# A change to a kernel

A Trainium2 kernel in raw Bass. Each change is traced through the code before it is run; then its result is given, and at the end why.

## The inputs

From the reference program:

~~~python
kernel_name = 'mk_vit_tower_d1_tok_img768_r4_afa6cb'
~~~

The reference program's inputs, by name, type and shape:

~~~text
x: float32 [8, 3, 128, 128]
L0_tok_ln_gamma: float32 [3840]
L0_tok_ln_beta: float32 [3840]
L0_tok_w: float32 [3840, 192]
L0_tok_b: float32 [192]
L0_attn_qkv_w: float32 [576, 192]
L0_attn_qkv_b: float32 [576]
L0_attn_out_w: float32 [192, 192]
L0_attn_out_b: float32 [192]
L0_ffn_router_w: float32 [8, 192]
L0_ffn_w1: float32 [8, 192, 768]
L0_ffn_b1: float32 [8, 768]
L0_ffn_w2: float32 [8, 768, 192]
L0_ffn_b2: float32 [8, 192]
~~~

## The kernel

This version passes the check below. Parts that the changes do not touch are left out, as marked.

~~~python
from contextlib import ExitStack
import concourse.bass as bass
from concourse import mybir
F32 = mybir.dt.float32
F32R = mybir.dt.float32r
U32 = mybir.dt.uint32
ALU = mybir.AluOpType
ACT = mybir.ActivationFunctionType
AX_X = mybir.AxisListType.X
P = 128
PATCH = 16
LN_EPS = 1e-5
# ... lines 13 to 15 left out
def vit_tower(nc, x, tok_gamma, tok_beta, tok_w, tok_b, qkv_w, qkv_b, out_w, out_b,
              router_w, w1, b1, w2, b2, out):
    B, C, IMG, _ = x.shape
    D = tok_w.shape[1]
    E, _, F = w1.shape
    GRID = IMG // PATCH
    S = GRID * GRID
    T = B * S
    TT = T // P
# ... lines 25 to 28 left out
    QR = PATCH // 2
    REM = D - P
    FC = F // P
    SPAN = 3 * D + D + E
# ... lines 33 to 35 left out
    NX = 8
# ... lines 37 to 39 left out
    PARTS = 2
    assert (D, HD, S, T, E, F) == (192, 16, 64, 512, 8, 768)
    with ExitStack() as ctx:
        def sb(name, shape, dt=F32):
            return ctx.enter_context(nc.sbuf_tensor(name, shape, dt))
        def sem(name):
            return ctx.enter_context(nc.semaphore(name))
        ps = ctx.enter_context(nc.psum_tensor("ps", [P, 8, 512], F32))
# ... lines 48 to 68 left out
        iota_e = sb("iota_e", [P, E])
# ... lines 70 to 84 left out
        xh = big_r[:, 0:NX * T].rearrange("p (k t) -> p k t", k=NX)
        xl = big_r[:, NX * T:].rearrange("p (k t) -> p k t", k=NX)
        sq = sb("sq", [P, 3, 2, T])
        halo = sb("halo", [P, 4 * T])
        x_halo = halo[:, 0:2 * T].rearrange("p (k t) -> p k t", k=2)
        sq_halo = halo[:, 2 * T:].rearrange("p (k t) -> p k t", k=2)
# ... lines 91 to 107 left out
        wraw = raw[0:WROWS, :].rearrange("p (n d) -> p n d", n=9)
        wat = sb("wat", [P, 3, SPAN], F32R)
        b1raw = sb("b1raw", [E * FC, P])
        b1t = sb("b1t", [P, E * FC])
        bqk = sb("bqk", [P, 4])
        bias_v = sb("bias_v", [P, 2])
        const_row = sb("const_row", [P, D])
        bn = sb("bn", [P, 2, TT, 6])
        mv = sb("mv", [P, 2, TT, 2])
        ve = sb("ve", [P, 2, TT])
        rs = sb("rs", [P, 2, TT])
        norm = sb("norm", [P, TT * 2 * P])
        n1 = n2 = norm[:, :].rearrange("p (t n) -> p t n", t=TT)
        tiles = [a.rearrange("p (w q x) -> p w q x", w=GRID, q=QR)
                 for a in (stage0[:, 0:TT * 2 * P], stage0[:, TT * 2 * P:2 * TT * 2 * P], norm[:, :])]
        nt = sb("nt", [P, 4, T], F32R)
        G, TG = 2, 2 * P
# ... lines 125 to 131 stand in the diff
        qt = sq[:, 0, :, :]
        kbd_a = sq[:, 1, 1, :].rearrange("p (i g k) -> p i g k", i=G, g=8)
        near_t = sq[:, 1, 0, :].rearrange("p (g t) -> p g t", g=G)
        sq_part = sq[:, 2, 1, :]
        b2_rows = sq[:, 0:2].rearrange("p a b t -> p (a b t)")[:, 0:E * D]
        kbd_b = sq[:, 2, 0, 0:B * 4 * NK].rearrange("p (i g k) -> p i g k", i=G, g=4)
        NS = NK + 2
        sc = sb("sc", [P, TT, HEADS, NS])
        pr = sb("pr", [P, TT, HEADS, NS])
        mx = sb("mx", [P, TT, HEADS])
        den = sb("den", [P, TT, HEADS])
        rden = sb("rden", [P, TT, HEADS])
        ao = merge[:, 0:TT * 2 * P].rearrange("p (t n) -> p t n", t=TT)
        aot = big_r[:, 0:4 * T].rearrange("p (k t) -> p k t", k=4)
        h2 = merge[:, TT * 2 * P:TT * (2 * P + D)].rearrange("p (t n) -> p t n", t=TT)
        acc = h2
        n2t = big_r[:, 4 * T:8 * T].rearrange("p (k t) -> p k t", k=4)
# ... lines 149 to 152 left out
        lg = sb("lg", [P, TT, E])
# ... lines 154 to 156 left out
        oh = sb("oh", [P, 2, TT, E])
        gs = sb("gs", [P, 4, TT])
        gates = sb("gates", [P, TT, E])
        lgt = halo[0:E, T:2 * T]
        d_gb, d_halo_w, d_tokb, d_rows, d_small, d_bqk, d_out = (
            sem(n) for n in ("d_gb", "d_halo_w", "d_tokb", "d_rows", "d_small", "d_bqk", "d_out"))
        d_img = [sem(f"d_img{c}") for c in range(C)]
        d_wsh = [[sem(f"d_wsh{half}_{s}") for s in range(SHIFTS)] for half in range(2)]
        d_stage = [sem("d_stage0"), sem("d_stage1")]
        s_first_cols = sem("s_first_cols")
        d_prev = [sem(f"d_prev{t}") for t in range(TT)]
        c_edge, c_pick, c_halo0, c_gath0, c_pool, c_band, c_shiftm, c_ones, c_mask, c_euler = (
            sem(n) for n in ("c_edge", "c_pick", "c_halo0", "c_gath0", "c_pool", "c_band", "c_shiftm", "c_ones",
                             "c_mask", "c_euler"))
        s_gbps, s_gb0, s_gb, s_picked, s_m, s_mw, s_gather = (
            sem(n) for n in ("s_gbps", "s_gb0", "s_gb", "s_picked", "s_m", "s_mw", "s_gather"))
        s_tile = [sem(f"s_tile{c}") for c in range(C)]
        s_xt, s_xhi, s_xlo, s_xsq = (sem(n) for n in ("s_xt", "s_xhi", "s_xlo", "s_xsq"))
# ... lines 175 to 182 stand in the diff
        s_t1, s_t2, s_h = (sem(n) for n in ("s_t1", "s_t2", "s_h"))
        s_bn, s_mv, s_ve, s_rs, s_n, s_ndup = (sem(n) for n in ("s_bn", "s_mv", "s_ve", "s_rs", "s_n", "s_ndup"))
        s_nt, s_nhi, s_nlo = (sem(n) for n in ("s_nt", "s_nhi", "s_nlo"))
        s_qt, s_qtsb, s_kt, s_kbd = (sem(n) for n in ("s_qt", "s_qtsb", "s_kt", "s_kbd"))
        s_vps, s_vbd, s_tok, s_vtok = (sem(n) for n in ("s_vps", "s_vbd", "s_tok", "s_vtok"))
        s_mask, s_maskx, s_prod, s_nearps, s_nearsb, s_sps, s_mx, s_sub, s_exp, s_rden = (
            sem(n) for n in ("s_mask", "s_maskx", "s_prod", "s_nearps", "s_nearsb", "s_sps", "s_mx", "s_sub", "s_exp", "s_rden"))
        s_ptps, s_pt, s_pv, s_nvp, s_nv, s_pvn, s_ao, s_aodup = (
            sem(n) for n in ("s_ptps", "s_pt", "s_pv", "s_nvp", "s_nv", "s_pvn", "s_ao", "s_aodup"))
        s_vbias, s_row, s_hrow, s_at, s_ahi, s_alo, s_op, s_h2 = (
            sem(n) for n in ("s_vbias", "s_row", "s_hrow", "s_at", "s_ahi", "s_alo", "s_op", "s_h2"))
        s_n2t, s_n2hi, s_n2lo = (sem(n) for n in ("s_n2t", "s_n2hi", "s_n2lo"))
        s_rl, s_rlsb, s_rt, s_gsub, s_gexp, s_gtop, s_gidx, s_gate = (
            sem(n) for n in ("s_rl", "s_rlsb", "s_rt", "s_gsub", "s_gexp", "s_gtop", "s_gidx", "s_gate"))
        d_b2, s_b2add = (sem(n) for n in ("d_b2", "s_b2add"))
        s_mm1, s_gelu, s_ghi, s_glo, s_mm2 = (sem(n) for n in ("s_mm1", "s_gelu", "s_ghi", "s_glo", "s_mm2"))
        s_w1hi, s_w2hi, s_w1m, s_w1lo, s_w2lo = (
            sem(n) for n in ("s_w1hi", "s_w2hi", "s_w1m", "s_w1lo", "s_w2lo"))
        s_evl, s_acc, s_dve = (sem(n) for n in ("s_evl", "s_acc", "s_dve"))
        block = ctx.enter_context(nc.Block())
        XB = [1, 2, 3, 4, 5, 6]
        HB = [1, 2, 3, 4]
        WB = [5, 0, 0, 5]
        EMB0, SQB, UB, BETAB = 1, 6, 0, 7
        NTB, QB, KB, VB, VRB, NB, SB = (6, 5), (2, 4), (1, 3), (6, 5), (1, 6, 3, 5), (2, 4), (0, 7)
# ... lines 208 to 214 stand in the diff
        MERGES = [(0, c, s) for s in range(SHIFTS) for c in (0, 1)]
        MERGES += [(0, 2, s) for s in range(SHIFTS)]
        MERGES += [(1, c, s) for s in range(1, SHIFTS) for c in (0, 1)]
        MERGES += ["halo 0", (1, 2, 1), "halo 1", (1, 2, 2), (1, 2, 3), (1, 2, 4)]
        def merged(half, c, s=SHIFTS - 1):
            return MERGES.index((half, c, s)) + 1
        WGROUPS = [(0, 0, 4, 0), (1, 0, 4, 0), (0, 4, 4, 384), (1, 4, 4, 384)]
        XGROUPS = 2 * C
        OFF = [0, 1, -1, PATCH, -PATCH]
        HEADS_OF = (slice(4, HEADS), slice(0, 4))
        ROWS_OF = (slice(0, P), slice(REM, P))
        LOCAL = (slice(0, 8), slice(4, 8))
        def pieces(first, last):
            cut = first + (last - first) // 16 * 16
            return [(first, cut)] + [(cut, last)] * (cut < last)
        def loads_of(half, s):
            lo = half * P + OFF[s]
# ... lines 232 to 244 left out
        def split_low(pool, e, slot):
            split_low_w1(pool, e, slot)
            split_low_w2(pool, e, slot)
        def split_low_w1(pool, e, slot, ready=0):
            st, ws = staged[slot], wsplit[slot]
            pool.wait_ge(s_w1hi, e * 2 + 1)
            nc.gpsimd.tensor_tensor(ws[:, W1L:W1L + F], st[:, 0:F], ws[:, W1H:W1H + F].bitcast(F32),
                                    ALU.subtract).then_inc(s_w1m, 1)
# ... lines 253 to 256 left out
            nc.gpsimd.tensor_tensor(ws[REM:P, W1R:W1R + F], st[REM:P, F:2 * F],
                                    ws[REM:P, W1R:W1R + F].bitcast(F32), ALU.subtract).then_inc(s_w1lo, 1)
            pool.wait_ge(s_w1lo, e + 1)
        def split_low_w2(pool, e, slot):
            st, ws = staged[slot], wsplit[slot]
            pool.wait_ge(s_w1lo, e + 1)
            pool.wait_ge(s_w2hi, e * 2 + 2)
            w2v = ws[:, W2S:].rearrange("p (c n) -> p c n", c=FC)
            nc.gpsimd.tensor_tensor(w2v[:, :, 0:D], st[:, 2 * F:].rearrange("p (c n) -> p c n", c=FC),
                                    w2v[:, :, D:].bitcast(F32), ALU.subtract).then_inc(s_w2lo, 1)
        def copy(o, a):
            return nc.scalar.activation(o, a, ACT.Copy)
        def split_high(slot, part):
            st, ws = staged[slot], wsplit[slot]
            if part < 2:
                to = (W1H, W1R)[part]
                copy(ws[:, to:to + F], st[:, part * F:(part + 1) * F]).then_inc(s_w1hi, 1)
            else:
                c = slice((part - 2) * FC // 2, (part - 1) * FC // 2)
                copy(ws[:, W2S:].rearrange("p (c n) -> p c n", c=FC)[:, c, D:],
                     st[:, 2 * F:].rearrange("p (c n) -> p c n", c=FC)[:, c]).then_inc(s_w2hi, 1)
        def small_dmas(sp):
# ... lines 279 to 282 left out
            sp.dma_start(wraw[0:E, 8, 0:D], router_w).then_inc(d_small, 16)
            sp.dma_start(b1raw[:], b1.rearrange("e (c p) -> (e c) p", p=P)).then_inc(d_small, 16)
            sp.dma_start(outb_row[:], every(out_b)).then_inc(d_rows, 16)
            for n, (o, r, m) in enumerate(((0, 0, P), (P, 0, REM), (D + REM, 0, P), (D, REM, REM))):
                sp.dma_start(bqk[r:r + m, n:n + 1], qkv_b[o:o + m].unsqueeze(1),
                             allow_slow_non_contiguous=True).then_inc(d_bqk, 16)
            for rows, n, o in ((slice(0, P), 0, 2 * D), (slice(0, REM), 1, 2 * D + P), (slice(REM, P), 1, 2 * D + P)):
                sp.dma_start(bias_v[rows, n:n + 1], qkv_b[o:o + rows.stop - rows.start].unsqueeze(1),
# ... lines 291 to 309 left out
        def load_expert(sp, e, slot):
# ... lines 311 to 313 left out
            for half in range(2):
                sp.dma_start(st[half * REM:half * REM + REM, F:2 * F],
# ... lines 316 to 320 left out
        def _(sp):
            wv = tok_w.rearrange("(p k) e -> p (k e)", k=SHIFTS * C)
            for c in range(C):
                for part in range(PARTS):
                    rows = QR // PARTS
                    sp.dma_start(early[:, (c * PARTS + part) * rows * IMG:(c * PARTS + part + 1) * rows * IMG],
                                 x[:, c].rearrange("b (r p q) w -> p r b (q w)", p=PARTS, q=rows)[part])\
# ... lines 328 to 356 left out
            sp.wait_ge(s_sps, G)
            sp.dma_start(b2_rows, b2.rearrange("e d -> (e d)").unsqueeze(0).broadcast_to([P, E * D])).then_inc(d_b2, 16)
            with sp.Fori(1, E // 2) as i:
# ... lines 360 to 363 left out
            for t in range(TT):
                sp.wait_ge(s_acc, E * TT + t + 1)
# ... lines 366 to 369 left out
        def _(pool):
# ... lines 371 to 446 left out
                                         base=0, pattern=[[-1, 2], [-8, 16]], channel_multiplier=1))
            then(nc.gpsimd.affine_select(out=near[:, 1], in_=near[:, 1], compare_op=ALU.not_equal, fill=NEG,
                                         base=0, pattern=[[-S, 16]], channel_multiplier=1))
            for e in range(E):
                nc.gpsimd.memset(iota_e[:, e:e + 1], float(e)).then_inc(c_mask, 1)
            pool.wait_ge(s_wlo, 2 * C + 1)
            pool.wait_ge(s_beta, 1)
            nc.gpsimd.memset(vv[0:1, :, 1], 0.0).then_inc(s_first_cols, 1)
            nc.gpsimd.memset(qk_prod[:, :, 1, :, 0:1], 0.0).then_inc(s_first_cols, 1)
            def rstd(which, g):
                pool.wait_ge(s_ve, which * G + g + 1)
                nc.gpsimd.tensor_tensor(rs[:, which, 2 * g:2 * g + 2], ve[:, which, 2 * g:2 * g + 2],
                                        neg_half[:, 0:2], ALU.pow).then_inc(s_rs, 1)
            pool.wait_ge(c_ones, 3)
            for g in range(G):
                ts = slice(2 * g, 2 * g + 2)
                pool.wait_ge(s_stat, g + 1)
# ... lines 464 to 482 stand in the diff
                for s in range(2):
                    nc.gpsimd.tensor_tensor(part_sum[g][:, s].rearrange("p t (g d) -> p t g d", d=HD),
                                            vv[:, ts, s].rearrange("p t (g d) -> p t g d", d=HD),
                                            pr[:, ts, :, NK + s].unsqueeze(3).broadcast_to([P, 2, HEADS, HD]),
                                            ALU.mult).then_inc(s_nvp, 1)
                pool.wait_ge(s_nvp, 2 * g + 2)
                nc.gpsimd.tensor_tensor(part_sum[g][:, 0], part_sum[g][:, 0], part_sum[g][:, 1],
                                        ALU.add).then_inc(s_nv, 1)
            for g in range(G):
                pool.wait_ge(s_vtok, 2 * g + 2)
                for t in (2 * g, 2 * g + 1):
# ... lines 494 to 500 stand in the diff
                                            const_row[:, :].unsqueeze(1).broadcast_to([P, TT, D]),
                                            ALU.add).then_inc(s_hrow, 1)
            pool.wait_ge(s_nv, G)
            rstd(1, 0)
            rstd(1, 1)
            pool.wait_ge(s_n2lo, G)
            split_low_w1(pool, 1, 1, 1)
            pool.wait_ge(c_euler, 1)
            pool.wait_ge(s_gsub, 1)
            nc.gpsimd.tensor_tensor(gs[:, 1], euler[:], gs[:, 0], ALU.pow).then_inc(s_gexp, 1)
            pool.wait_ge(s_glo, 3)
            split_low_w2(pool, 1, 1)
            with pool.Fori(1, E // 2) as i:
                for slot in range(2):
                    split_low(pool, i * 2 + slot, slot)
        @block.scalar
        def _(act):
# ... lines 518 to 523 left out
            copy(gb[:, :, 0].rearrange("p h (k c) -> p h k c", c=C), gb_nat[:, :, :, 0:C]).then_inc(s_gb0, 1)
            for g in range(XGROUPS):
# ... lines 526 to 528 left out
                for out_t, s_done in ((xh, s_xhi), (sq, s_xsq)):
                    if out_t is xh:
                        dst = xh[:, c:2 * C:C, :]
                    else:
                        dst = sq[:, c]
                    dst = dst.rearrange("p k (b y w) -> p k b y w", b=B, w=GRID)[:, :, :, :, 4 * wh:4 * wh + 4]
                    nc.scalar.activation(dst, src, ACT.Copy if out_t is xh else ACT.Square).then_inc(s_done, 1)
            for k in range(2):
                for wh in range(2):
                    act.wait_ge(s_ht, 2 * k + wh + 1)
                    src = ps[:, HB[2 * k + wh], :].rearrange("p (w y h b) -> p h b y w", w=4, b=B, h=2)
                    dst = x_halo[:, k].rearrange("p (b y w) -> p b y w", b=B, y=GRID)[:, :, :, 4 * wh:4 * wh + 4]
                    copy(dst[0:64], src[0:64, k]).then_inc(s_hcopy, 1)
                    to, of = ((1, 0), (0, 1))[k]
                    rows = GRID - 1
                    copy(dst[64:HALO, :, to:to + rows], src[64:HALO, 1 - k, :, of:of + rows]).then_inc(s_hcopy, 1)
            def merged_high(half, c):
                act.wait_ge(s_merge, merged(half, c))
                copy(wlmh[:, half * C + c, HIGH0:], w_sum[:, half, c]).then_inc(s_whi, 1)
            def small_high(n):
                rem, _, _, col = WGROUPS[n]
# ... lines 550 to 559 stand in the diff
            merged_high(0, 0)
            merged_high(0, 1)
            act.wait_ge(d_wsh[1][0], loads_of(1, 0))
            for c in range(C):
                nc.scalar.activation(w_sum[:, 1, c], wsh[:, 0, 1, c * D:(c + 1) * D], ACT.Copy,
                                     scale=gb[:, 1, 0, c:c + 1]).then_inc(s_scaled, 1)
            act.wait_ge(s_hcopy, 8)
            act.wait_ge(s_hedge, 2)
            nc.scalar.activation(sq_halo[0:HALO], x_halo[0:HALO], ACT.Square).then_inc(s_hsq, 1)
            merged_high(0, 2)
            copy(xh[0:HALO, 2 * C:NX], x_halo[0:HALO]).then_inc(s_hhi, 1)
            act.wait_ge(c_ones, 3)
            copy(wlmh[0:HALO, 2 * C:NX, D:D + 2],
                 ones_f[0:HALO, 0:4].rearrange("p (k n) -> p k n", k=2)).then_inc(s_mw, 1)
            act.wait_ge(s_sumsq, 1)
            copy(sq_part, ps[:, SQB, :]).then_inc(s_sqpart, 1)
            merged_high(1, 0)
            merged_high(1, 1)
            act.wait_ge(s_beta, 1)
            copy(beta_part, ps[:, BETAB, 0:D]).then_inc(s_betapart, 1)
            act.wait_ge(s_merge, MERGES.index("halo 1") + 1)
            copy(wlmh[0:HALO, 2 * C:NX, HIGH0:], wm_halo[0:HALO]).then_inc(s_whi, 1)
            act.wait_ge(d_small, 16 * SMALL_DMAS)
            copy(wraw[:, 0:8, D:], wraw[:, 0:8, P:D]).then_inc(s_wdup, 1)
            copy(wraw[0:E, 8, D:], wraw[0:E, 8, P:D]).then_inc(s_wdup, 1)
            merged_high(1, 2)
            act.wait_ge(s_beta, 2)
            copy(u_bias[:], ps[:, BETAB, 0:2 * D].rearrange("p (k n) -> p k n", k=2)).then_inc(s_bias, 1)
            nc.scalar.activation(st4[:, 1], ps[:, BETAB, 400:400 + 2 * TT:2], ACT.Copy,
                                 scale=1.0 / FEAT).then_inc(s_meansq, 1)
            small_high(0)
            small_high(1)
            act.wait_ge(s_mask, 2)
            copy(mask_x[:], mask[:, :].unsqueeze(1).unsqueeze(1).broadcast_to([P, 2, HEADS, NS])).then_inc(s_maskx, 1)
# ... lines 594 to 600 stand in the diff
                copy(dst[:, 0:4:2, g * TG:(g + 1) * TG],
                     ps[:, banks[g], :].rearrange("p (k t) -> p k t", k=2)).then_inc(done, 1)
            def transposed_q(g):
                cols = slice(g * TG, (g + 1) * TG)
                act.wait_ge(s_qt, g + 1)
                for rows, n, of, col in ((slice(REM, P), 1, slice(0, REM), 0), (slice(0, REM), 0, slice(REM, P), 0),
                                         (slice(REM, P), 0, slice(0, REM), 1)):
                    nc.scalar.activation(qt[rows, n, cols], ps[of, QB[g], col * TG:(col + 1) * TG], ACT.Identity,
                                         bias=bqk[of, col:col + 1]).then_inc(s_qtsb, 1)
            def values(g):
                act.wait_ge(s_tok, 2 * g + 2)
                copy(vv[:, 2 * g:2 * g + 2, 0], ps[:, VB[g], 0:2 * D].rearrange("p (t n) -> p t n", t=2)).then_inc(s_vtok, 2)
            def near_rows(g):
                act.wait_ge(s_nearps, g + 1)
                copy(near_t[:, g], ps[:, NB[g], 0:TG]).then_inc(s_nearsb, 1)
            def exponentials(g):
                act.wait_ge(s_sub, g + 1)
                nc.scalar.activation(pr[:, 2 * g:2 * g + 2], sc[:, 2 * g:2 * g + 2], ACT.Exp,
                                     scale=float(HD) ** -0.5).then_inc(s_exp, 1)
            def transposed_p(g):
                act.wait_ge(s_ptps, g + 1)
                copy(ptsb[:, g * TG:(g + 1) * TG], ps[0:PROWS, PTB[g], 0:TG]).then_inc(s_pt, 1)
            def last_columns_again(which, g, dst):
                for t in (2 * g, 2 * g + 1):
# ... lines 625 to 633 stand in the diff
            values(0)
            last_columns_again(0, 1, n1)
            high_parts(1, s_nt, NTB, nt, s_nhi)
            act.wait_ge(s_emb, G)
            act.wait_ge(d_stage[1], 16 * STAGE_DMAS)
            split_high(1, 0)
            split_high(1, 1)
            near_rows(0)
            transposed_q(1)
            exponentials(0)
            values(1)
            near_rows(1)
            transposed_p(0)
            split_high(1, 2)
            exponentials(1)
            split_high(1, 3)
            transposed_p(1)
            for g in range(G):
                act.wait_ge(s_ao, g + 1)
                copy(ao[:, 2 * g:2 * g + 2, D:], ao[:, 2 * g:2 * g + 2, P:D]).then_inc(s_aodup, 1)
                high_parts(g, s_at, ATB, aot, s_ahi)
            nc.scalar.activation(table_in[:], neg_half[:, 0:1], ACT.Gelu)
            for g in range(G):
                last_columns_again(1, g, n2)
                high_parts(g, s_n2t, N2B, n2t, s_n2hi)
            def pair(i, last, first=False):
                for j in range(2 * FC):
                    k, f, slot = i * (2 * FC) + j, j % FC, j // FC
                    act.wait_ge(s_mm1, k + 1)
                    nc.scalar.activation(gf[:, j % NG], ps[:, HPB[j % 4], :], ACT.Gelu,
                                         bias=b1t[:, bass.ds(k, 1)]).then_inc(s_gelu, 1)
                    act.wait_ge(s_gelu, k + 1)
                    copy(g_hi[:, j % NG], gf[:, j % NG]).then_inc(s_ghi, 1)
# ... lines 667 to 670 left out
                    if 1 <= f <= 4:
                        split_high(1 - slot, f - 1)
            pair(0, False, first=True)
            with act.Fori(1, E // 2 - 1) as i:
                pair(i, False)
            pair(E // 2 - 1, True)
        @block.tensor
        def _(pe):
# ... lines 679 to 688 left out
            def warm(count):
                for _ in range(count):
# ... lines 691 to 724 left out
            def rows(ch):
                return slice(0, P if ch < 2 * C else HALO)
            ORDER = (0, 1, 2, 3, 4, 6, 7, 5)
            def embed(ch, t):
                tok = slice(t * P, (t + 1) * P)
                nc.tensor.matmul(ps[:, EMB0 + t, 0:LMH], xh[rows(ch), ch, tok], wlmh[rows(ch), ch, :],
                                 start=(ch == ORDER[0]), stop=False)
                return nc.tensor.matmul(ps[:, EMB0 + t, D:LMH], xl[rows(ch), ch, tok], wlmh[rows(ch), ch, D:],
                                        start=False, stop=(ch == ORDER[-1]))
            n_beta = [0]
            BETAS = 2 * C * SHIFTS + 3
            def beta_product(columns, rows_of_w):
                n = n_beta[0]
                n_beta[0] += 1
                tile = slice(n % 4 * 32, n % 4 * 32 + 2)
                return nc.tensor.matmul(ps[tile, BETAB, 0:D], columns, rows_of_w, start=False, stop=(n >= BETAS - 4))
            def small_transposes(n):
                rem, r0, nr, _ = WGROUPS[n]
                for r in range(nr):
                    mm = nc.tensor.transpose(ps[:, WB[n], r * WROWS:(r + 1) * WROWS],
                                             wraw[:, r0 + r, rem * P:(rem + 1) * P], ident[0:WROWS, 0:WROWS])
                if r0:
                    mm = nc.tensor.transpose(ps[:, WB[n], 384:384 + E], wraw[0:E, 8, rem * P:(rem + 1) * P],
                                             ident[0:E, 0:E])
                if n == 3:
                    mm = nc.tensor.transpose(ps[:, WB[n], 400:400 + E * FC], b1raw[:], ident[0:E * FC, 0:E * FC])
                mm.then_inc(s_watps, 1)
            def beta_products(half, shifts=range(SHIFTS)):
                for s in shifts:
                    pe.wait_ge(d_wsh[half][s], loads_of(half, s))
                    for c in range(C):
                        beta_product(gb[:, half, s, c:C + c + 1:C], wsh[:, s, half, c * D:(c + 1) * D])
            nc.tensor.matmul(ps[:, BETAB, 0:D], band[0:1, 0:P], band[0:1, 0:D], start=True, stop=False)
            pe.wait_ge(s_gb0, 1)
            beta_products(0)
            beta_products(1, (0, 1))
            def chunk(ch, tiles=range(TT)):
                pe.wait_ge(s_wlo, ORDER.index(ch) + 1 - (ORDER.index(ch) > 5))
                for t in tiles:
                    mm = embed(ch, t)
                    if ch == ORDER[-1] and t % 2:
                        mm.then_inc(s_emb, 1)
            pe.wait_ge(s_hcopy, 8)
            pe.wait_ge(s_mw, 1)
# ... lines 769 to 809 left out
            pe.wait_ge(s_wdup, 2)
            small_transposes(0)
            small_transposes(1)
            pe.wait_ge(s_hhi, 1)
            pe.wait_ge(s_hlo, 1)
# ... lines 815 to 820 left out
            pe.wait_ge(s_watlo, 2)
            small_transposes(2)
# ... lines 823 to 833 left out
            def nx(cols):
                return lambda a: nt[:, a, cols]
            def wx_(cols):
                return lambda b: wat[:, b, cols]
            def transposed_q(g):
                cols = slice(g * TG, (g + 1) * TG)
                triple(ps[:, QB[g], 0:TG], nx(cols), wx_(slice(0, P)), False)
                triple(ps[:, QB[g], TG:2 * TG], nx(cols), wx_(slice(P, 2 * P)), False).then_inc(s_qt, 1)
            def transposed_k(g):
                cols = slice(g * TG, (g + 1) * TG)
                triple(ps[:, KB[g], 0:TG], nx(cols), wx_(slice(2 * P, 3 * P)), False).then_inc(s_kt, 1)
            def values(t):
                own = slice(t * P, (t + 1) * P)
                triple(ps[:, VB[t // 2], t % 2 * D:(t % 2 + 1) * D], nx(own), wx_(slice(2 * D, 3 * D)), True).then_inc(s_tok, 1)
# ... lines 848 to 854 left out
            def masks(g):
                pe.wait_ge(s_maskx, 1)
                nc.tensor.matmul(ps[:, SB[g], 0:2 * HEADS * NS], ident, mask_x[:, :].rearrange("p t g s -> p (t g s)"),
                                 start=True, stop=False)
            def scores_of(g):
                return ps[:, SB[g], 0:2 * HEADS * NS].rearrange("p (t g s) -> p t g s", t=2, s=NS)
            def strided_scores(g):
                pe.wait_ge(s_qtsb, 3 * g + 3)
                pe.wait_ge(s_kbd, 2 * g + 2)
                for n, kbd in enumerate((kbd_a, kbd_b)):
                    at, heads = ROWS_OF[n], HEADS_OF[n]
                    for b in range(4 * g, 4 * g + 4):
                        rows = slice(b % 2 * S, (b % 2 + 1) * S)
                        nc.tensor.matmul(scores_of(g)[rows, b // 2 % 2, heads, 0:NK], qt[at, n, b * S:(b + 1) * S],
# ... lines 869 to 886 left out
            def keep_busy(count, bank=N2B[1]):
                for _ in range(count):
                    nc.tensor.matmul(ps[:, bank, :], wat[:, 0, 0:P], wat[:, 0, 0:512], start=True, stop=True)
# ... lines 890 to 895 left out
            def strided_values(g):
                pe.wait_ge(s_vbd, 2 * g + 2)
                pe.wait_ge(s_pt, g + 1)
                for b in range(4 * g, 4 * g + 4):
                    n = b // 2 % 2
                    mm = nc.tensor.matmul(ps[b % 2 * S:(b % 2 + 1) * S, PVB[g], n * D:(n + 1) * D],
                                          ptsb[:, b * S:(b + 1) * S], vbd[0:PROWS, b], start=True, stop=True)
                mm.then_inc(s_pv, 1)
            def projection(g):
                own = [slice((2 * g + n) * P, (2 * g + n + 1) * P) for n in range(2)]
                w = wx_(slice(OUT0, OUT0 + D))
                pe.wait_ge(s_ahi, g + 1)
                high_products(ps[:, OB[g], 0:D], lambda a: aot[:, a, own[0]], w, True)
                pe.wait_ge(s_alo, g + 1)
                low_products(ps[:, OB[g], 0:D], lambda a: aot[:, a, own[0]], w, True)
                triple(ps[:, OB[g], D:2 * D], lambda a: aot[:, a, own[1]], w, True).then_inc(s_op, 1)
            pe.wait_ge(s_meansq, 1)
# ... lines 913 to 922 stand in the diff
            high_products(ps[:, QB[0], 0:TG], nx(first_half), wx_(slice(0, P)))
            high_products(ps[:, KB[0], 0:TG], nx(first_half), wx_(slice(2 * P, 3 * P)))
            pe.wait_ge(s_nlo, 1)
# ... lines 926 to 943 stand in the diff
            pe.wait_ge(s_nhi, 2)
            pe.wait_ge(s_nlo, 2)
            transposed_q(1)
            near_scores(0)
            pe.wait_ge(s_row, 1)
            transposed_k(1)
            values(2)
            values(3)
            strided_scores(1)
            repeated_v(0)
            near_by_heads(1)
            repeated_v(1)
            transposed_p(0)
            near_scores(1)
            strided_values(0)
            repeated_v(2)
            transposed_p(1)
# ... lines 961 to 993 left out
            transposes(0, n2, s_n, lambda t: TT + t + 1, N2B, s_n2t, s_ndup)
            for g in range(G):
                cols = slice(g * TG, (g + 1) * TG)
                pe.wait_ge(s_n2hi, g + 1)
                router = ps[0:E, RB, cols], lambda a: n2t[:, a, cols], wx_(slice(ROUT0, ROUT0 + E))
                chunk0 = ps[:, HPB[0], cols], router[1], lambda b: wsplit[0][:, offs[b]:offs[b] + P]
# ... lines 1000 to 1006 left out
                for j in range(1, EARLY):
                    if (g, j) == (0, 1):
                        transposes(1, n2, s_n, lambda t: TT + t + 1, N2B, s_n2t, s_ndup)
                    mm = triple(ps[:, HPB[j], cols], lambda a: n2t[:, a, cols],
# ... lines 1011 to 1014 left out
            for t in range(TT):
                mm = nc.tensor.transpose(ps[:, RTB, t * E:(t + 1) * E], lgt[:, t * P:(t + 1) * P], ident[0:E, 0:E])
            mm.then_inc(s_rt, 1)
            def last_layer2(fs):
                i = E // 2 - 1
                for t in range(TT):
                    tok = slice(t * P, (t + 1) * P)
                    for f in fs:
# ... lines 1023 to 1026 left out
                        if f == 0:
                            pe.wait_ge(s_acc, (E - 1) * TT + t + 1)
# ... lines 1029 to 1033 left out
            def steps(i, last):
                for j in range(2 * FC):
# ... lines 1036 to 1041 left out
                    if last and j >= FC:
                        if j == FC:
                            pe.wait_ge(s_w2lo, E)
# ... lines 1045 to 1050 left out
            with pe.Fori(0, E // 2 - 1) as i:
                steps(i, False)
            steps(E // 2 - 1, True)
        @block.vector
        def _(dve):
            def tt(o, a, b, op):
                return nc.vector.tensor_tensor(o, a, b, op)
# ... lines 1058 to 1069 left out
            def low_pixels(g):
# ... lines 1071 to 1078 left out
                tt(part(xl), src, part(xh).bitcast(F32), ALU.subtract).then_inc(s_xlo, 1)
# ... lines 1080 to 1114 left out
            def low_weights(n, ch, source, rows):
                dve.wait_ge(s_whi, n)
                tt(wlmh[rows, ch, 0:D], source, wlmh[rows, ch, HIGH0:].bitcast(F32), ALU.subtract).then_inc(s_wlo, 1)
# ... lines 1118 to 1131 left out
            tt(picked[0:HALO], ps[0:HALO, UB, 0:60].rearrange("p (k j n) -> p k j n", k=2, j=2),
# ... lines 1133 to 1142 left out
                merge(1, 1, s)
            dve.wait_ge(s_gb, 2)
            dve.wait_ge(d_halo_w, 16 * HALO_W_DMAS)
            merge_halo(0)
            merge(1, 2, 1)
            low_weights(4, C, w_sum[:, 1, 0], slice(0, P))
            merge_halo(1)
            low_weights(5, C + 1, w_sum[:, 1, 1], slice(0, P))
            merge(1, 2, 2)
            dve.wait_ge(s_hhi, 1)
            tt(xl[0:HALO, 2 * C:NX], x_halo[0:HALO], xh[0:HALO, 2 * C:NX].bitcast(F32),
               ALU.subtract).then_inc(s_hlo, 1)
            merge(1, 2, 3)
            merge(1, 2, 4)
            low_weights(6, slice(2 * C, NX), wm_halo[0:HALO], slice(0, HALO))
            low_weights(7, C + 2, w_sum[:, 1, 2], slice(0, P))
            dve.wait_ge(c_mask, E)
# ... lines 1160 to 1170 stand in the diff
                ts = slice(2 * g, 2 * g + 2)
                dve.wait_ge(s_emb, g + 1)
                link(nc.vector.tensor_scalar(st4[:, 0, ts].unsqueeze(2), ps[:, EMB0 + 2 * g:EMB0 + 2 * g + 2, D:D + 1],
                                             -1.0 / FEAT, None, ALU.mult))
                dve.wait_ge(s_meansq, 1)
                link(tt(st4[:, 2, ts], st4[:, 0, ts], st4[:, 0, ts], ALU.mult))
                link(tt(st4[:, 3, ts], st4[:, 1, ts], st4[:, 2, ts], ALU.subtract))
                nc.vector.tensor_scalar(st4[:, 4, ts], st4[:, 3, ts], LN_EPS, None, ALU.add).then_inc(s_stat, 1)
            def less_mean(g):
                for t in (2 * g, 2 * g + 1):
                    nc.vector.scalar_tensor_tensor(out=t_a[:, t], in0=u_sum, scalar=st4[:, 0, t:t + 1],
                                                   in1=ps[:, EMB0 + t, HIGH0:LMH], op0=ALU.mult,
                                                   op1=ALU.add).then_inc(s_t1, 1)
            def with_low_weights(g):
                for t in (2 * g, 2 * g + 1):
                    dve.wait_ge(s_t1, t + 1)
                    tt(t_a[:, t], t_a[:, t], ps[:, EMB0 + t, 0:D], ALU.add).then_inc(s_t2, 1)
# ... lines 1188 to 1203 left out
            def normalised(which, g, src, dst):
                dve.wait_ge(s_rs, which * G + g + 1)
                for t in (2 * g, 2 * g + 1):
                    nc.vector.tensor_scalar(dst[:, t, 0:D], src[:, t], mv[:, which, t, 0:1],
                                            rs[:, which, t:t + 1], ALU.subtract, ALU.mult).then_inc(s_n, 1)
            def low_parts(g, hi_ready, banks, dst, done):
                dve.wait_ge(hi_ready, g + 1)
                cols = slice(g * TG, (g + 1) * TG)
                tt(dst[:, 1:4:2, cols], ps[:, banks[g], :].rearrange("p (k t) -> p k t", k=2),
                   dst[:, 0:4:2, cols].bitcast(F32), ALU.subtract).then_inc(done, 1)
            def keys_of(g, n):
                return ps[:, KB[g], 0:TG] if n == 0 else ps[REM:P, QB[g], TG:2 * TG]
            def key_blocks(g):
                dve.wait_ge(d_bqk, 16 * BQK_DMAS)
                dve.wait_ge(s_kt, g + 1)
                dve.wait_ge(s_qtsb, 3 * g + 3)
                for n, kbd in enumerate((kbd_a, kbd_b)):
                    at, heads = ROWS_OF[n], LOCAL[n].stop - LOCAL[n].start
                    keys = keys_of(g, n)[:, 0:TG:STRIDE]
                    nc.vector.scalar_tensor_tensor(
                        out=kbd[at, g], in0=keys.unsqueeze(1).broadcast_to([at.stop - at.start, heads, 4 * NK]),
                        scalar=bqk[at, 2 + n:3 + n],
                        in1=head_of_row[at, LOCAL[n]].unsqueeze(2).broadcast_to([at.stop - at.start, heads, 4 * NK]),
                        op0=ALU.add, op1=ALU.mult).then_inc(s_kbd, 1)
            patch_statistics(0)
            dve.wait_ge(s_bias, 1)
            less_mean(0)
            with_low_weights(0)
            embedding(0)
            statistics(0, 0, h, s_h, lambda t: t + 1)
# ... lines 1234 to 1239 stand in the diff
            statistics(0, 1, h, s_h, lambda t: t + 1)
            key_blocks(0)
            normalised(0, 1, h, n1)
            def near_products(g):
                dve.wait_ge(s_first_cols, 2)
                dve.wait_ge(s_qtsb, 3 * g + 3)
                for n, at in enumerate(ROWS_OF):
                    for s in range(2):
                        nc.vector.scalar_tensor_tensor(
                            out=qk_prod[at, g, s, n, s:TG], in0=keys_of(g, n)[:, 0:TG - s],
                            scalar=bqk[at, 2 + n:3 + n], in1=qt[at, n, g * TG + s:(g + 1) * TG],
                            op0=ALU.add, op1=ALU.mult).then_inc(s_prod, 1)
            def v_blocks(n):
                dve.wait_ge(s_vps, n + 1)
                tt(vbd[0:PROWS, 2 * n:2 * n + 2].rearrange("p b (g d) -> p b g d", d=HD),
                   ps[0:PROWS, VRB[n], 0:2 * D].rearrange("p (b g d) -> p b g d", b=2, d=HD),
                   head_of_key[0:PROWS, :].unsqueeze(1).unsqueeze(3).broadcast_to([PROWS, 2, HEADS, HD]),
                   ALU.mult).then_inc(s_vbd, 1)
            def scores(g):
# ... lines 1259 to 1263 left out
                tt(sc[:, ts], from_pe, mx[:, ts].unsqueeze(3).broadcast_to([P, 2, HEADS, NS]),
                   ALU.subtract).then_inc(s_sub, 1)
# ... lines 1266 to 1270 left out
            def outputs(g):
# ... lines 1272 to 1275 left out
                tt(acc_g[:, 1], acc_g[:, 0], ps[:, PVB[g], 0:2 * D].rearrange("p (t n) -> p t n", t=2),
# ... lines 1277 to 1279 left out
                tt(ao[:, ts, 0:D].rearrange("p t (g d) -> p t g d", d=HD),
# ... lines 1281 to 1283 left out
            low_parts(1, s_nhi, NTB, nt, s_nlo)
            dve.wait_ge(d_rows, 16)
            dve.wait_ge(s_vbias, 1)
            tt(const_row[:], ps[:, VBB, 0:D], outb_row[:], ALU.add).then_inc(s_row, 1)
# ... lines 1288 to 1300 left out
            def residual(g):
# ... lines 1302 to 1304 left out
                tt(h2[:, ts], h[:, ts], ps[:, OB[g], 0:2 * D].rearrange("p (t n) -> p t n", t=2),
# ... lines 1306 to 1314 left out
            def two_largest():
                dve.wait_ge(s_rt, 1)
                nc.vector.tensor_copy(lg[:, :, :], ps[:, RTB, 0:TT * E].rearrange("p (t e) -> p t e", t=TT))\
# ... lines 1318 to 1322 left out
                tt(gs[:, 0], top[:, :, 1], top[:, :, 0], ALU.subtract).then_inc(s_gsub, 1)
# ... lines 1324 to 1326 left out
            def their_experts():
                dve.wait_ge(s_gidx, TT)
                link(nc.vector.tensor_copy(topf[:], topi[:]))
                iota3 = iota_e[:, :].unsqueeze(1).broadcast_to([P, TT, E])
                for n in range(2):
                    link(tt(oh[:, n], iota3, topf[:, :, n:n + 1].broadcast_to([P, TT, E]), ALU.is_equal))
            def gate_values():
# ... lines 1334 to 1336 left out
                link(tt(gs[:, 3], gs[:, 1], gs[:, 2], ALU.mult))
                for n in range(2):
                    link(tt(oh[:, n], oh[:, n], gs[:, 2 + n].unsqueeze(2).broadcast_to([P, TT, E]), ALU.mult))
                tt(gates[:], oh[:, 0], oh[:, 1], ALU.add).then_inc(s_gate, 1)
# ... lines 1341 to 1348 left out
            def low_hidden(i, j):
                dve.wait_ge(s_ghi, i * (2 * FC) + j + 1)
                tt(g_lo[:, j % NG], gf[:, j % NG], g_hi[:, j % NG].bitcast(F32), ALU.subtract).then_inc(s_glo, 1)
            def add_last_expert():
                e = E - 1
# ... lines 1354 to 1388 left out
            nc.vector.tensor_copy(lgt[:], ps[0:E, RB, :]).then_inc(s_rlsb, 1)
# ... lines 1390 to 1396 left out
            with dve.Fori(1, E // 2 - 1) as i:
                pair(i, False)
            pair(E // 2 - 1, True)
# ... lines 1400 to 1418 left out
~~~

## The check

Each version is built for the chip and then run in the instruction-level simulator with its race detector on. The run must end, and the outputs must be finite and agree with the reference within bounds. A version can fail by a data race, a semaphore race, a deadlock, NaN or inf, wrong values, a read of memory that it has not written, or a refusal by the build. The simulator fills memory that was never written with NaN and refuses most reads of bytes that still belong to an earlier tile.

## Change 1, to the kernel above

~~~diff
--- before.py
+++ after.py
@@ -125,7 +125,6 @@
         vv = shifted[:, 0:TT * 2 * D].rearrange("p (t s n) -> p t s n", t=TT, s=2)
         qk_prod = shifted[:, TT * 2 * D:TT * 2 * D + G * 4 * TG].rearrange("p (g s k t) -> p g s k t", g=G, s=2, k=2)
         vbd = shifted[:, TT * 5 * D:TT * 5 * D + B * D].rearrange("p (b n) -> p b n", b=B)
-        wat_raw = halo[:, 0:2 * (SPAN - 384)].rearrange("p (k n) -> p k n", k=2)
         part_sum = [a.rearrange("p (r t n) -> p r t n", r=2, t=2) for a in (halo[:, 4 * D:8 * D], raw[:, 8 * D:12 * D])]
         PROWS = HEADS * (NK + 2)
         ptsb = halo[0:PROWS, 3 * T:4 * T]
@@ -175,8 +174,8 @@
         s_ht, s_hcopy, s_hedge, s_hhi, s_hlo, s_hsq = (
             sem(n) for n in ("s_ht", "s_hcopy", "s_hedge", "s_hhi", "s_hlo", "s_hsq"))
         s_merge, s_scaled, s_whi, s_wlo = (sem(n) for n in ("s_merge", "s_scaled", "s_whi", "s_wlo"))
-        s_wdup, s_watps, s_wathi, s_watlo, s_watlo_v, s_watraw = (
-            sem(n) for n in ("s_wdup", "s_watps", "s_wathi", "s_watlo", "s_watlo_v", "s_watraw"))
+        s_wdup, s_watps, s_wathi, s_watlo = (
+            sem(n) for n in ("s_wdup", "s_watps", "s_wathi", "s_watlo"))
         s_beta, s_bias, s_emb, s_sumsq, s_meansq = (sem(n) for n in ("s_beta", "s_bias", "s_emb", "s_sumsq", "s_meansq"))
         s_first, s_betapart, s_sqpart = (sem(n) for n in ("s_first", "s_betapart", "s_sqpart"))
         s_stat, s_pow = (sem(n) for n in ("s_stat", "s_pow"))
@@ -208,7 +207,6 @@
         PTB, PVB, ATB, OB, N2B = (2, 4), (0, 7), (1, 6), (2, 4), (3, 5)
         RB, VBB, RTB = 7, 3, 6
         EARLY = 3
-        IDLE = 2
         LAG = 3
         HPB = [0, 1, 2, 3]
         AB = [4, 5, 6, 7]
@@ -464,19 +462,10 @@
                 nc.gpsimd.tensor_tensor(st4[:, 5, ts], st4[:, 4, ts], neg_half[:, ts], ALU.pow).then_inc(s_pow, 1)
                 if g == 0:
                     rstd(0, 0)
-            for n in (2, 3):
-                pool.wait_ge(s_watraw, n - 1)
-                if n == 3:
-                    pool.wait_ge(s_watlo_v, 1)
-                rem = WGROUPS[n][0]
-                rows = slice(REM, P) if rem else slice(0, P)
-                nc.gpsimd.tensor_tensor(wat[rows, 2 if rem else 1, 384:], wat_raw[rows, n - 2],
-                                        wat[rows, 2 if rem else 0, 384:].bitcast(F32),
-                                        ALU.subtract).then_inc(s_watlo_v, 1)
-            pool.wait_ge(s_watlo_v, 2)
             rstd(0, 1)
-            pool.wait_ge(s_nlo, G)
+            pool.wait_ge(s_n, TT)
             split_low_w1(pool, 0, 0)
+            split_low_w2(pool, 0, 0)
             def near_values(g):
                 ts = slice(2 * g, 2 * g + 2)
                 pool.wait_ge(s_exp, g + 1)
@@ -494,7 +483,6 @@
                     pool.wait_ge(d_prev[t], 16 * len(pieces(1, P)))
                 near_values(g)
                 if g == 0:
-                    split_low_w2(pool, 0, 0)
                     pool.wait_ge(s_n, TT)
                     pool.wait_ge(s_row, 1)
                     nc.gpsimd.tensor_tensor(h[:, :, :], h[:, :, :],
@@ -550,10 +538,6 @@
                 act.wait_ge(s_watps, n + 1)
                 width = 384 if col == 0 else SPAN - 384
                 copy(wat[:, 2 if rem else 0, col:col + width], ps[:, WB[n], 0:width]).then_inc(s_wathi, 1)
-                if col:
-                    act.wait_ge(s_hlo, 1)
-                    act.wait_ge(s_wathi, n + 1)
-                    copy(wat_raw[:, n - 2], ps[:, WB[n], 0:width]).then_inc(s_watraw, 1)
             act.wait_ge(s_m, 1)
             copy(wlmh[:, 0:2 * C, D:D + 2].rearrange("p (h c) k -> p h c k", h=2),
                  mcol[:, :, :].unsqueeze(2).broadcast_to([P, 2, C, 2])).then_inc(s_mw, 1)
@@ -594,7 +578,6 @@
             act.wait_ge(d_stage[0], 16 * STAGE_DMAS)
             split_high(0, 0)
             split_high(0, 1)
-            split_high(0, 2)
             small_high(2)
             def high_parts(g, ps_ready, banks, dst, done):
                 act.wait_ge(ps_ready, g + 1)
@@ -625,9 +608,10 @@
                     act.wait_ge(s_n, which * TT + t + 1)
                     copy(dst[:, t, D:], dst[:, t, P:D]).then_inc(s_ndup, 1)
             last_columns_again(0, 0, n1)
+            small_high(3)
             high_parts(0, s_nt, NTB, nt, s_nhi)
-            small_high(3)
             copy(b1t[:], ps[:, WB[3], 400:400 + E * FC]).then_inc(s_wathi, 1)
+            split_high(0, 2)
             split_high(0, 3)
             act.wait_ge(d_bqk, 16 * BQK_DMAS)
             transposed_q(0)
@@ -913,10 +897,8 @@
             pe.wait_ge(s_watlo, 2)
             pe.wait_ge(s_bias, 1)
             masks(1)
-            for _ in range(IDLE):
-                nc.tensor.matmul(ps[:, NTB[0], :], xh[:, 0, 0:P], xh[:, 0, :], start=True, stop=True)
+            small_transposes(3)
             transposes(0, n1, s_n, lambda t: t + 1, NTB, s_nt, s_ndup)
-            small_transposes(3)
             pe.wait_ge(s_t2, 2)
             first_half = slice(0, TG)
             pe.wait_ge(s_nhi, 1)
@@ -926,18 +908,18 @@
             low_products(ps[:, QB[0], 0:TG], nx(first_half), wx_(slice(0, P)))
             triple(ps[:, QB[0], TG:2 * TG], nx(first_half), wx_(slice(P, 2 * P)), False).then_inc(s_qt, 1)
             low_products(ps[:, KB[0], 0:TG], nx(first_half), wx_(slice(2 * P, 3 * P))).then_inc(s_kt, 1)
+            pe.wait_ge(s_watlo, 3)
+            masks(0)
             pe.wait_ge(s_t2, TT)
-            pe.wait_ge(s_watlo_v, 2)
+            pe.wait_ge(s_watlo, 4)
             pe.wait_ge(s_wathi, 5)
+            values(0)
+            values(1)
             pe.wait_ge(d_bqk, 16 * BQK_DMAS)
             for n, (col, part) in enumerate(((0, 0), (0, 1), (1, 2))):
                 mm = nc.tensor.matmul(ps[:, VBB, 0:D], bias_v[:, col:col + 1].broadcast_to([P, P]),
                                       wat[:, part, OUT0:OUT0 + D].bitcast(F32), start=(n == 0), stop=(n == 2))
             mm.then_inc(s_vbias, 1)
-            values(0)
-            values(1)
-            pe.wait_ge(s_watraw, 1)
-            masks(0)
             strided_scores(0)
             transposes(1, n1, s_n, lambda t: t + 1, NTB, s_nt, s_ndup)
             near_by_heads(0)
@@ -1160,11 +1142,13 @@
             nc.vector.tensor_reduce(mask[:, 0:NK], tri_p[:], AX_X, ALU.add).then_inc(s_mask, 1)
             nc.vector.tensor_reduce(mask[:, NK:], near[:], AX_X, ALU.min).then_inc(s_mask, 1)
             def small_low_part(n):
-                rem, width = WGROUPS[n][0], 384
+                rem, _, _, col = WGROUPS[n]
+                width = 384 if col == 0 else SPAN - 384
                 dve.wait_ge(s_wathi, n + 1)
                 rows = slice(REM, P) if rem else slice(0, P)
-                tt(wat[rows, 2 if rem else 1, 0:width], ps[rows, WB[n], 0:width],
-                   wat[rows, 2 if rem else 0, 0:width].bitcast(F32), ALU.subtract).then_inc(s_watlo, 1)
+                cols = slice(col, col + width)
+                tt(wat[rows, 2 if rem else 1, cols], ps[rows, WB[n], 0:width],
+                   wat[rows, 2 if rem else 0, cols].bitcast(F32), ALU.subtract).then_inc(s_watlo, 1)
             small_low_part(0)
             small_low_part(1)
             def patch_statistics(g):
@@ -1234,6 +1218,8 @@
             patch_statistics(1)
             normalised(0, 0, h, n1)
             less_mean(1)
+            small_low_part(2)
+            small_low_part(3)
             low_parts(0, s_nhi, NTB, nt, s_nlo)
             with_low_weights(1)
             embedding(1)
~~~

### Trace

1. The hunks in order.
- `wat_raw` (a view of `halo`) is removed.
- Semaphores `s_watlo_v` and `s_watraw` are removed, and `IDLE` with them.
- Pool: the two low-part subtractions into `wat[.., 384:]` go; `s_nlo >= G` becomes `s_n >= TT`; `split_low_w2(pool, 0, 0)` moves up behind `split_low_w1`.
- Act: the copy PSUM to `wat_raw` goes from `small_high`.
- Act: `split_high(0, 2)` moves later; `small_high(3)` moves ahead of `high_parts(0, ...)`.
- PE: the idle matmuls into `NTB[0]` go; `small_transposes(3)` moves ahead of `transposes(0, ...)`.
- PE: `masks(0)` moves up behind `s_watlo >= 3`; `s_watlo >= 4` replaces `s_watlo_v >= 2`; `values(0)`, `values(1)` move ahead of the `VBB` matmuls.
- DVE: `small_low_part` takes a column range; calls 2 and 3 are added, reading `ps[:, WB[n]]`.

2. Numbers. `WB = [5, 0, 0, 5]`, `NTB = (6, 5)`, `VB = (6, 5)`, `SB = (0, 7)`, `QB = (2, 4)`, `KB = (1, 3)`, `VBB = 3`. `SPAN = 576 + 192 + 8 = 776`, so width is 392 for n = 2, 3. `s_wathi`: 1, 2, 3, 4 from `small_high(0..3)`, 5 from the `b1t` copy. `s_watlo`: 1 to 4, all from DVE. Operands are legal: DVE with one PSUM input, 392 columns inside one bank, the same F32R output form as n = 0, 1.

3. Can the new waits close a cycle? DVE `small_low_part(3)` waits `s_wathi >= 4`. Act reaches `small_high(3)` after `last_columns_again(0, 0, n1)`, which needs `s_n >= 2`, given by `normalised(0, 0, h, n1)` earlier on DVE. It needs `s_watps >= 4` from `small_transposes(3)`, behind PE waits `s_meansq`, `s_watlo >= 2`, `s_bias`, `s_maskx`, all given early. PE `s_t2 >= TT` needs `with_low_weights(1)`, after `low_parts(0)`, which needs `s_nhi >= 1` from `high_parts(0)`, which needs `transposes(0)`. No cycle. Pool's `s_w2hi >= 2` comes from `split_high(0, 3)` on Act, whose preceding waits do not depend on pool work after that point.

4. Bank 0, n = 2. Act reads `ps[:, 0, 0:392]` in `small_high(2)` (increment 3). DVE waits `s_wathi >= 3` and reads it. PE overwrites it in `masks(0)` behind `pe.wait_ge(s_watlo, 3)`. Count 3 requires the third DVE op, which followed Act's read. Closed by that wait.

5. Bank 5, the PE write of n = 3. Earlier readers are `small_high(0)` and `small_low_part(0)`; `pe.wait_ge(s_watlo, 2)` stands ahead of `small_transposes(3)`. `values(0)` writes bank 6 after `pe.wait_ge(s_nlo, 1)`, which follows both readers of `NTB[0]`. Later writes of bank 5 (`transposes(1)`, `values(2)`) come behind `s_watlo >= 4` and `s_wathi >= 5`.

6. Bank 5, the readers of n = 3. Act order after the change:
- `small_high(3)`: copy of `ps[:, 5, 0:392]`, `s_wathi` to 4;
- `high_parts(0, ...)`: waits `s_nt >= 1`, reads bank 6;
- `copy(b1t[:], ps[:, WB[3], 400:400 + E * FC])`: bank 5, columns 400:448, all 128 partitions, `s_wathi` to 5.

DVE `small_low_part(3)`: `rem = 1`, rows `64:128`, waits `dve.wait_ge(s_wathi, n + 1)` = 4, then reads `ps[64:128, 5, 0:392]`. Is the DVE read ordered against the `b1t` copy? DVE waits for 4, not 5, so it need not follow the copy. Does the copy follow the DVE read? Act's waits between are `s_nt >= 1` only. PE gives `s_nt` in `transposes(0)`, whose arguments name `s_n` and `s_ndup`; ahead of it PE has waited `s_watlo >= 2`, not 4. The `s_n` values involved come from `normalised(0, 0)`, before `small_low_part(3)`. The body of `transposes` is left out, but it cannot wait for `s_watlo >= 4` without regard to this change, since that count did not exist before.

So ScalarE reads bank 5, quadrants 2 and 3, while VectorE may read the same bank and quadrants at other columns. The Trainium skill, page "PSUM — Partial Sum Buffer", states that a ScalarE read with a VectorE read on one bank × quadrant collides, disjoint columns included, with wrong data for the readers. In the passing version only Act read bank 5 here, and pool worked from the SBUF copy `wat_raw`. The timing is also close: DVE runs `less_mean(1)` and `small_low_part(2)` first, while Act runs `high_parts(0)`. This is an unordered bank conflict.

7. Could `s_wathi >= 4` be met by another set of increments? Increments 4 and 5 come from one engine whose queue is FIFO; value 4 arrives with `small_high(3)`, and the PE wait for 5 covers all. The DVE wait names the data it needs. No separate semaphore fault is shown.

8. `wat` overlap. `small_high(2)` writes `wat[:, 0, 384:]`, DVE n = 2 writes `wat[:, 1, 384:]`; `small_high(3)` writes `wat[:, 2, 384:]`, DVE n = 3 rewrites rows 64:128 in place after `s_wathi >= 4`. Readers `values` (columns 384:576) and the `VBB` matmuls sit behind `s_watlo >= 4`. Written before read.

9. Removed pool waits: `s_watraw`, `s_watlo_v`, `s_nlo >= G`. `split_low_w1` keeps `s_w1hi >= 1`; lines 253 to 256 are left out. `split_low_w2` keeps `s_w1lo >= 1` and `s_w2hi >= 2`. Whether `wsplit[0]` shares bytes with `nt` or an earlier buffer is in lines left out. `part_sum[0]` in `halo[:, 768:1536]` is written after `s_exp`, far downstream of the `x_halo` reads; dropping `wat_raw` removes one user of `halo`.

10. `VBB = 3` is written after `s_t2 >= TT`, so the embedding reads of bank 3 are done; `transposed_k(1)` still waits `s_row >= 1`. The move behind `values` changes nothing there.

11. Weighing. No deadlock, no unwritten read and no illegal operand appears in the printed lines. The one fault found is in step 6: the DVE read of bank 5 in `small_low_part(3)` and the Act read of bank 5 for `b1t` have no semaphore path in either direction. It should be reported as a PSUM bank conflict; the remaining doubt is whether the detector flags two reads of disjoint columns.

Verdict before the run: it fails with a data race (chance of passing: 17 in 100).

### Result

The version failed with a data race.

~~~text
PsumBankConflict: PSUM bank conflict (core 0): DVE READ(ps) and the earlier Activation READ(ps) both use PSUM bank 5, partitions 64-95, and nothing orders them: the earlier instruction is Activation instruction #54 and engine DVE is only synchronized with Activation instructions through #52.
Prior Instruction I-505 : ACT Activation out=[dt.float32@b1t_set:[[48, 128], [1, 48]]] in=[dt.float32@ps_set+2960:[[4096, 128], [1, 48]], 0, 1, 0] func=ActivationFunctionType.Copy  update:S[s_wathi]++1
Current Instruction I-1980 : DVE TensorTensor wait:S[s_wathi]>=4 out=[dt.float32r@wat_set+150928:[[2328, 64], [1, 392]]] in=[dt.float32@ps_set+264704:[[4096, 64], [1, 392]], dt.float32@wat_set+150928:[[2328, 64], [1, 392]]] op=AluOpType.subtract  update:S[s_watlo]++1
~~~

## Trying a fix

Step 6 found it: Activation instruction #54 is the `b1t` copy of bank 5, columns 400:448, raising `s_wathi` to 5; the DVE TensorTensor is `small_low_part(3)`, which waits only for 4, hence synchronized through #52. Its wait must include that copy.

~~~diff
--- before.py
+++ after.py
@@ -1145,5 +1145,5 @@
                 rem, _, _, col = WGROUPS[n]
                 width = 384 if col == 0 else SPAN - 384
-                dve.wait_ge(s_wathi, n + 1)
+                dve.wait_ge(s_wathi, 5 if n == 3 else n + 1)
                 rows = slice(REM, P) if rem else slice(0, P)
                 cols = slice(col, col + width)
~~~

At count 5 both ScalarE reads of bank 5 are complete, so the DVE read follows them; PE already waits for that count before reusing the bank. The copy needs `s_nt >= 1`, fed by `normalised(0, 0, h, n1)` earlier on DVE, so no cycle shows. The remaining risk is a second hidden fault from the earlier `split_low_w2(pool, 0, 0)`, whose buffer layout is left out, or from the reordered PE writes. Chance of passing: 83 in 100.

The patched version passed the check.

The run confirms that waiting for count 5 orders the two reads, and the check finds no second fault; a chip was not tried. It cures the fault. It gives up the overlap of `small_low_part(3)` with `high_parts(0, s_nt, NTB, nt, s_nhi)` on Act, though `low_parts(0, ...)` next on DVE waits for that anyway. Moving the `b1t` copy directly behind `small_high(3)`, with the same wait, would also serve, untested. The DVE wait did not have to include the copy: a wait for `s_watlo >= 4` on Act in front of the `b1t` copy would order the pair the other way, also untested.

## Why change 1 failed

The rule is in the Trainium skill, "PSUM — Partial Sum Buffer": two engines on one bank × quadrant collide, read against read and disjoint columns included. The `b1t` copy also stands in the passing kernel, where GpSimd subtracted from the SBUF copy `wat_raw`, so DVE never read this group.

On a chip, overlapping reads would raise `PSUM_COLLISION` (status 1004) and return wrong data; not run.

The trace in hindsight. Step 6 decided it, and the message confirms its pair. The doubt in step 11 is settled: the detector does flag two reads of disjoint columns. Step 6 rested partly on the left-out body of `transposes`; the message shows that nothing there orders the pair. Step 9 rested on left-out lines for `split_low_w1` and the layout of `wsplit[0]`. The patched version keeps those pool edits and passes, so the check finds no fault in them.

To carry over. When a change lets VectorE read a PSUM bank directly instead of an SBUF copy, list every ScalarE read of that bank × quadrant, other columns included. Check that waits place each of them either before or after the VectorE read.
